# A change to a kernel

A Trainium2 kernel in raw Bass. Each change is traced through the code before it is run; then its result is given, and at the end why.

## The inputs

From the reference program:

~~~python
kernel_name = 'mk_adaln_d1_jaxref_r4_b2f533'
~~~

The reference program's inputs, by name, type and shape:

~~~text
L0_attn_x: float32 [8, 512, 256]
L0_attn_Wq: float32 [256, 256]
L0_attn_bq: float32 [256]
L0_attn_Wk: float32 [256, 256]
L0_attn_bk: float32 [256]
L0_attn_Wv: float32 [256, 256]
L0_attn_bv: float32 [256]
L0_attn_Wo: float32 [256, 256]
L0_attn_bo: float32 [256]
L0_attn_token_positions: int32 [512]
L0_ffn_switch_w: float32 [256, 8]
L0_ffn_switch_b: float32 [8]
L0_ffn_w1: float32 [8, 256, 1024]
L0_ffn_b1: float32 [8, 1024]
L0_ffn_w2: float32 [8, 1024, 256]
L0_ffn_b2: float32 [8, 256]
L0_c: float32 [8, 256]
L0_wmod: float32 [256, 1536]
~~~

## The kernel

This version passes the check below. Parts that the changes do not touch are left out, as marked.

~~~python
import concourse.bass as bass
from concourse import mybir
from contextlib import ExitStack, nullcontext
from math import prod
F32 = mybir.dt.float32
F16 = mybir.dt.float16
BF16 = mybir.dt.bfloat16
I32 = mybir.dt.int32
ALU = mybir.AluOpType
ACT = mybir.ActivationFunctionType
AX = mybir.AxisListType
B, S, D = 8, 512, 256
H = 16
DK = D // H
P = 128
QT = S // P
NT = B * QT
KC = D // P
E, F = 8, 1024
# ... lines 20 to 22 left out
G = H // HG
NU = B * G
# ... lines 25 to 27 left out
SCALE = 1.0 / DK ** 0.5
LN_EPS = 1e-5
ADA_MIN = 0.25
LEAD = 5
# ... lines 32 to 43 left out
EXP_UPTO = [1 + max(i for i, s in enumerate(EXP_SHOTS) if s[0] == kb) for kb in range(QT)]
P_AT = [HG * sum(S - P * k for k in range(kb)) for kb in range(QT + 1)]
# ... lines 46 to 49 left out
def build(nc, x, wq, bq, wk, bk, wv, bv, wo, bo, switch_w, switch_b, w1, b1, w2, b2, c, wmod,
          rope_cos, rope_sin, out):
    with ExitStack() as whole:
        sems = {}
        def sem(name):
            if name not in sems:
# ... lines 56 to 62 stand in the diff
        mod_t = sb("mod_t", [P, 6 * KC, B])
        ident = sb("ident", [P, P])
        ident16 = sb("ident16", [P, P], F16)
        attention_part(nc, sem, x, wq, bq, wk, bk, wv, bv, wo, bo, c, wmod, rope_cos, rope_sin,
                       row_dram, gates_dram, mod_t, ident, ident16)
# ... lines 68 to 83 left out
def attention_part(nc, sem, x, wq, bq, wk, bk, wv, bv, wo, bo, c, wmod, rope_cos, rope_sin,
                   row_dram, gates_dram, mod_t, ident, ident16):
    with ExitStack() as ctx:
        def sb(name, shape, dt=F32):
            return ctx.enter_context(nc.sbuf_tensor(name, shape, dt))
# ... lines 89 to 93 left out
        xr = sb("xr", [P, 2, QT, D])
# ... lines 95 to 100 left out
        h_t = sb("h_t", [P, KC, P])
        rot_a = sb("rot_a", [P, 2 * D])
        rot_b = sb("rot_b", [P, 2 * D])
        rot = sb("rot", [P, 2 * D])
        q_aug = sb("q_aug", [P, 2, QT, H * HW], F16)
        k_aug = sb("k_aug", [P, H * HW], F16)
        q_t = sb("q_t", [P, 2, H // 2, S], F16)
        k_t = sb("k_t", [P, 2, H // 2, S], F16)
        v_sb = sb("v_sb", [P, 2, QT, H, 32])
        prob = sb("prob", [P, 2, P_AT[QT]])
# ... lines 111 to 113 left out
        att = sb("att", [P, 2, QT, D])
        att_t = sb("att_t", [P, KC, P])
        gated = sb("gated", [P, D])
        w_qkv = sb("w_qkv", [P, KC, 3 * D])
        w_o = sb("w_o", [P, KC, D])
# ... lines 119 to 126 stand in the diff
        ps_max, ps_sc = bank_pair("ps_max"), bank_pair("ps_sc")
        ps_pv, ps_nd = bank("ps_pv"), bank("ps_nd")
        nat = prob[:, 0, 0:3 * KC * D].rearrange("p (w c i) -> p w c i", w=3, c=KC)
        nat_o = prob[:, 1, 0:KC * D].rearrange("p (c i) -> p c i", c=KC)
        wmod_sb = prob[:, 0, 1536:1536 + KC * 6 * D].rearrange("p (c n) -> p c n", c=KC)
        c_sb = prob[0:B, 1, 512:512 + D]
# ... lines 133 to 144 stand in the diff
        xr_loaded = [sem("xr_loaded0"), sem("xr_loaded1")]
# ... lines 146 to 163 stand in the diff
        max_ps, max_done, negmax_done = sem("max_ps"), sem("max_done"), sem("negmax_done")
        shift_ps, shift_kept = sem("shift_ps"), sem("shift_kept")
        sc_ps, exp_done, masked = sem("sc_ps"), sem("exp_done"), sem("masked")
        pv_ps, u_kept, den_ps = sem("pv_ps"), sem("u_kept"), sem("den_ps")
        recip_done, att_done = sem("recip_done"), sem("att_done")
        o_ps, gated_done, x1_done = sem("o_ps"), sem("gated_done"), sem("x1_done")
        block = ctx.enter_context(nc.Block())
        def place(n):
            return (n // QT) % 2, n % QT
        def lead_banks(T):
            return (ps_b[:, :], ps_a[:, :]) if T % 2 == (LEAD - 1) % 2 else (ps_sc[:, 1, :], ps_sc[:, 0, :])
        @block.sync
# ... lines 176 to 199 stand in the diff
            def store_x1(b):
                sp.wait_ge(x1_done, QT * (b + 1))
                sp.dma_start(x1_v[b], xr[:, b % 2, :, :]).then_inc(x1_stored[b % 2], 16)
            def load_xr(b):
                sp.wait_ge(x1_stored[b % 2], 16 * (b // 2))
                sp.dma_start(xr[:, b % 2, :, :], x_v[b]).then_inc(xr_loaded[b % 2], 16)
            sp.dma_start(row_dram[:, AT_GATE:AT_GATE + D].rearrange("(b s) d -> b s d", b=B),
                         gates_dram[1].rearrange("(b d) -> b d", b=B)[:, None, :].to_broadcast([B, S, D])).then_inc(gate_rows_saved, 16)
            load_xs(2)
            for b in range(2, B):
                if b + 1 < B:
# ... lines 211 to 213 left out
            for b in range(B - 2, B):
                store_x1(b)
            for half in range(2):
                sp.wait_ge(x1_stored[half], 16 * (B // 2))
            sp.wait_ge(gate_rows_saved, 16)
        @block.gpsimd
        def _(pool):
            nc.gpsimd.memset(ident[:, :], 0.0).then_inc(idents_done, 1)
            nc.gpsimd.memset(ident16[:, :], 0.0).then_inc(idents_done, 1)
            pool.wait_ge(idents_done, 2)
# ... lines 224 to 230 stand in the diff
            nc.gpsimd.memset(k_aug[:, :].rearrange("p (h w) -> p h w", w=HW)[:, :, 3 * DK:3 * DK + 1], 1.0).then_inc(consts_done, 1)
            nc.gpsimd.memset(k_aug[:, :].rearrange("p (h w) -> p h w", w=HW)[:, :, 3 * DK + 1:HW], 0.0).then_inc(consts_done, 1)
# ... lines 233 to 239 stand in the diff
            def rotate(T):
                par, t = place(T)
# ... lines 242 to 260 stand in the diff
                    nc.gpsimd.affine_select(out=tri_w[half, side, :], in_=tri_w[half, side, :], compare_op=ALU.not_equal, fill=1.0,
# ... lines 262 to 268 stand in the diff
                                        pattern=[[0, 2], [0, HW]], channel_multiplier=-1).then_inc(consts_done, 1)
                for side, cols, fill in ((0, slice(0, P), 0.0), (1, slice(0, HW), 1.0), (1, slice(HW, P), 0.0)):
# ... lines 271 to 277 stand in the diff
                    rstd_of(T + 2)
            for U in range(NU):
                T = U + LEAD
                clear_future(U, 0)
                if T < NT:
                    rotate(T)
# ... lines 284 to 291 stand in the diff
            pe.wait_ge(idents_done, 4)
            def weight_transposes(w, ps):
                for ic in range(KC):
                    for oc in range(KC):
                        last = nc.tensor.transpose(ps[:, (ic * KC + oc) * P:(ic * KC + oc + 1) * P],
                                                   w[:, oc, ic * P:(ic + 1) * P], ident[:, :])
                last.then_inc(wt_ps, 1)
            def modulation(first_part, ps):
                for n in range(2 * KC):
                    at = first_part * D + n * P
                    for k in range(KC):
                        last = mm(ps[:, n * B:(n + 1) * B], wmod_sb[:, k, at:at + P], c_t[:, k, :],
                                  start=(n == 0 and k == 0), stop=(k == KC - 1), skip_group_check=True)
                last.then_inc(mod_ps, 1)
            def raw_gates(ps):
                for n, part in enumerate((2, 5)):
                    for k in range(KC):
                        last = mm(ps[0:B, n * D:(n + 1) * D], c_t[:, k, :], wmod_sb[:, k, part * D:(part + 1) * D],
                                  start=(n == 0 and k == 0), stop=(k == KC - 1), skip_group_check=True)
                last.then_inc(gates_ps, 1)
            pe.wait_ge(silu_done, 1)
            for k in range(KC):
                last = nc.tensor.transpose(ps_b[:, k * B:(k + 1) * B], c_silu[:, k * P:(k + 1) * P], ident[0:B, 0:B])
            last.then_inc(ct_ps, 1)
            pe.wait_ge(w_loaded, 48)
            for n, ps in enumerate((ps_sc[:, 0, :], ps_sc[:, 1, :], ps_max[:, 0, :])):
                weight_transposes(nat[:, n, :, :], ps)
# ... lines 319 to 321 left out
            def x_transposes(T, ps, divided=0):
                pe.wait_ge(xhat_done, T + 1)
                ge(pe, att_done, divided)
                for k in range(KC):
                    last = nc.tensor.transpose(ps[:, k * P:(k + 1) * P], xhat[:, k * P:(k + 1) * P], ident[:, :])
                last.then_inc(xt_ps, 1)
            def project_qk(T, k, ps, kept_before):
# ... lines 329 to 343 stand in the diff
                pe.wait_ge(hi_done, 2 * T + 2)
                pe.wait_ge(lo_done, 2 * T + 2)
                pe.wait_ge(row_cleared, T + 1)
                for m in range(H // 2):
                    last = nc.tensor.transpose(ps.bitcast(F16)[:, m * P:(m + 1) * P],
                                               q_aug[:, par, t, m * P:(m + 1) * P], ident16[:, :])
                last.then_inc(aug_ps, 1)
            def k_transposes(T, ps):
                pe.wait_ge(v_kept, T + 1)
                for m in range(H // 2):
                    last = nc.tensor.transpose(ps.bitcast(F16)[:, m * P:(m + 1) * P],
                                               k_aug[:, m * P:(m + 1) * P], ident16[:, :])
                last.then_inc(aug_ps, 1)
            def max_scores(V, s):
                par, g = place(V)
# ... lines 359 to 364 left out
                for m in range(n):
                    pair = 2 * g + first + m
                    for j in range(2):
                        rows = slice(HW * j, HW * (j + 1))
                        mm(ps_max[:, j, m * L:(m + 1) * L], q_t[rows, par, pair, qt * P:(qt + 1) * P],
                           k_t[rows, par, pair, 0:L], start=(m == 0), stop=False, skip_group_check=True)
                for side in range(2):
                    for j in range(2):
                        rows = slice(HW * j, HW * (j + 1))
                        at = L - P + HW * side
                        o = ps_max[:, j, 0:n * L].rearrange("p (m l) -> p m l", m=n)[:, :, at:at + HW]
                        last = mm(o, tri_w[rows, side, :], tri[rows, 0:n, :], start=False, stop=(side == 1),
                                  skip_group_check=True)
                last.then_inc(max_ps, 1)
            def shift_rows(V):
                par, g = place(V)
# ... lines 381 to 388 left out
            def scores(U, s):
                par, g = place(U)
# ... lines 391 to 396 left out
                for m in range(n):
                    pair = 2 * g + first + m
                    for j in range(2):
                        rows = slice(HW * j, HW * (j + 1))
                        last = mm(ps_sc[:, j, m * L:(m + 1) * L], k_t[rows, par, pair, kb * P:(kb + 1) * P],
                                  q_t[rows, par, pair, kb * P:S], start=(m == 0), stop=(m == n - 1),
                                  skip_group_check=True)
                last.then_inc(sc_ps, 1)
            def weigh(U, kb):
                par, g = place(U)
                pe.wait_ge(masked, QT * U + kb + 1)
                L = S - P * kb
                p_kb = prob[:, U % 2, P_AT[kb]:P_AT[kb + 1]].rearrange("p (j m q) -> p j m q", j=2, m=2)
                for m in range(2):
                    for j in range(2):
                        col = 2 * m + j
                        last = mm(ps_pv[32 * col:32 * col + 32, kb * P:S], v_sb[:, par, kb, HG * g + col, :],
                                  p_kb[:, j, m, :], start=(kb == 0), stop=(kb == QT - 1), skip_group_check=True)
# ... lines 415 to 425 left out
            def att_transposes(X, units):
                par, t = place(X)
                pe.wait_ge(att_done, units)
                ge(pe, x1_done, X)
                for k in range(KC):
                    last = nc.tensor.transpose(ps_nd[:, k * P:(k + 1) * P], att[:, par, t, k * P:(k + 1) * P], ident[:, :])
                last.then_inc(att_tp, 1)
# ... lines 433 to 445 stand in the diff
                for k in range(KC):
                    project_qk(T, k, ps_q, T - 1)
                project_v(T, ps_v, T - 1)
                if T + 1 < LEAD:
                    x_transposes(T + 1, ps_pv)
                if T == 0:
                    pe.wait_ge(wo_loaded, 16)
                    weight_transposes(nat_o, ps_max[:, 1, :])
                if T == 1:
# ... lines 455 to 460 stand in the diff
                    k_transposes(T - 1, ps_v)
# ... lines 462 to 468 stand in the diff
            for U in range(NU):
                T, V, X = U + LEAD, U + 1, U - QT
                for s in range(NSHOT):
                    if V < NU:
# ... lines 473 to 485 left out
                    if s == 4:
                        if X >= 0:
                            att_transposes(X, U)
                        weigh(U, 1)
                    if s == 5:
                        if X >= 0:
                            project_out(X)
# ... lines 493 to 498 left out
                        if V < NU:
                            shift_rows(V)
            weigh(NU - 1, 3)
            tokens_first(NU - 1)
            for X in range(NT - QT, NT):
                att_transposes(X, NU)
                project_out(X)
        @block.scalar
        def _(act):
            act.wait_ge(c_loaded, 16)
            nc.scalar.activation(c_exp, c_sb, ACT.Exp, scale=-1.0).then_inc(c_exp_done, 1)
            for n, ps in enumerate((ps_sc[:, 0, :], ps_sc[:, 1, :], ps_max[:, 0, :])):
                act.wait_ge(wt_ps, n + 1)
                nc.scalar.activation(w_qkv[:, :, n * D:(n + 1) * D], ps.rearrange("p (i o) -> p i o", i=KC),
                                     ACT.Copy).then_inc(wt_kept, 1)
            def keep_v(T, ps, after_unit=None):
                par, t = place(T)
# ... lines 516 to 518 left out
                nc.scalar.activation(v_sb[:, par, t, :, 0:DK], ps[:, 0:D].rearrange("p (h d) -> p h d", h=H),
                                     ACT.Copy).then_inc(v_kept, 1)
            def hi_parts(T):
                par, t = place(T)
                act.wait_ge(rot_done, T + 1)
                r = rot[:, :].rearrange("p (w h d) -> p w h d", w=2, h=H)
                q_v = q_aug[:, par, t, :].rearrange("p (h w) -> p h w", w=HW)[:, :, 0:4 * DK]
                q_v = q_v.rearrange("p h (a d) -> p h a d", d=2 * DK)[:, :, :, 0:DK]
                k_v = k_aug[:, :].rearrange("p (h w) -> p h w", w=HW)[:, :, 0:2 * DK].rearrange("p h (a d) -> p h a d", a=2)
                for w, v in ((0, q_v), (1, k_v)):
                    nc.scalar.activation(v, r[:, w, :, None, :].to_broadcast([P, H, 2, DK]), ACT.Copy).then_inc(hi_done, 1)
            def keep_kt(T, ps):
                par, t = place(T)
                act.wait_ge(aug_ps, 2 * T + 2)
                nc.scalar.activation(k_t[:, par, :, t * P:(t + 1) * P],
                                     ps.bitcast(F16).rearrange("p (m q) -> p m q", q=P), ACT.Copy).then_inc(kt_kept, 1)
            def keep_att(X):
                act.wait_ge(att_tp, X + 1)
                nc.scalar.activation(att_t[:, :, :].rearrange("p k m -> p (k m)"), ps_nd[:, 0:KC * P], ACT.Copy).then_inc(att_kept, 1)
            def keep_shift(V):
                par, g = place(V)
# ... lines 540 to 542 left out
            def exps(U, s):
# ... lines 544 to 546 left out
                p_kb = prob[:, U % 2, P_AT[kb]:P_AT[kb + 1]].rearrange("p (j mq) -> p j mq", j=2)
# ... lines 548 to 552 left out
            for T in range(LEAD):
                keep_v(T, lead_banks(T)[1])
                if T == 0:
                    act.wait_ge(wt_ps, 4)
                    nc.scalar.activation(w_o[:, :, :], ps_max[:, 1, :].rearrange("p (i o) -> p i o", i=KC), ACT.Copy).then_inc(wt_kept, 1)
# ... lines 558 to 561 left out
            act.wait_ge(gates_saved, 16)
            keep_shift(0)
            for U in range(NU):
                T, V, X = U + LEAD, U + 1, U - QT
                for s in range(NSHOT):
# ... lines 567 to 572 left out
                    if s == 4 and X >= 0:
                        keep_att(X)
                if T < NT:
                    keep_kt(T, ps_a[:, :])
                if V < NU:
                    keep_shift(V)
            keep_u(NU - 1)
            for X in range(NT - QT, NT):
                keep_att(X)
        @block.vector
        def _(dve):
            done = [0]
            def link(ins):
                done[0] += 1
                ins.then_inc(setup_chain, 1)
                dve.wait_ge(setup_chain, done[0])
            one_plus = mod_s[:, 0, :]
            dve.wait_ge(c_exp_done, 1)
# ... lines 591 to 602 stand in the diff
                nc.vector.tensor_copy(mod_t[:, at:at + KC, :], ps[:, 0:KC * B].rearrange("p (n b) -> p n b", b=B)).then_inc(mod_kept, 1)
                nc.vector.tensor_scalar(mod_t[:, at + KC:at + 2 * KC, :], ps[:, KC * B:2 * KC * B].rearrange("p (n b) -> p n b", b=B),
                                        1.0, None, ALU.add).then_inc(mod_kept, 1)
            def keep_gates():
                dve.wait_ge(gates_ps, 1)
                link(nc.vector.tensor_copy(mod_r, ps_nd[0:B, :].rearrange("p (g d) -> p g d", g=2)))
                link(nc.vector.tensor_scalar(mod_s, mod_r, 0.0, 2.0, ALU.is_ge, ALU.mult))
# ... lines 610 to 617 stand in the diff
                    dve.wait_ge(xs_loaded[par], 16 * (T // (2 * QT) + 1))
                nc.vector.bn_stats(bn[:, :], xs[:, par, t, :]).then_inc(stats_done, 1)
                dve.wait_ge(stats_done, T + 1)
                nc.vector.bn_aggr(mean_var[:, :], bn[:, :]).then_inc(mv_done, 1)
                dve.wait_ge(mv_done, T + 1)
                nc.vector.tensor_scalar(var_eps[:, :], mean_var[:, 1:2], LN_EPS, None, ALU.add).then_inc(var_done, 1)
            def normalise(T):
                par, t = place(T)
                dve.wait_ge(rstd_done, T + 1)
                nc.vector.tensor_scalar(xhat[:, :], xs[:, par, t, :], mean_var[:, 0:1], rstd[:, :],
                                        ALU.subtract, ALU.mult).then_inc(xhat_done, 1)
            def modulate(T, ps):
                b = T // QT
                dve.wait_ge(xt_ps, T + 1)
                for k in range(KC):
                    nc.vector.tensor_scalar(h_t[:, k, :], ps[:, k * P:(k + 1) * P],
                                            mod_t[:, KC + k, b:b + 1], mod_t[:, k, b:b + 1],
                                            ALU.mult, ALU.add).then_inc(ht_done, 1)
            def rope(T, ps):
                t = T % QT
                dve.wait_ge(qk_ps, T + 1)
                qk = ps.rearrange("p (h d) -> p h d", d=DK)
                nc.vector.tensor_tensor(rot_a[:, :].rearrange("p (h d) -> p h d", d=DK), qk,
                                        cos_t[:, t, None, :].to_broadcast([P, 2 * H, DK]), ALU.mult).then_inc(rope_done, 1)
                qk2 = ps.rearrange("p (h d two) -> p h d two", two=2, d=DK // 2)
                b2 = rot_b[:, :].rearrange("p (h d two) -> p h d two", two=2, d=DK // 2)
                s2 = sin_t[:, t, :].rearrange("p (d two) -> p d two", two=2)
                for e in range(2):
                    nc.vector.tensor_tensor(b2[:, :, :, e], qk2[:, :, :, 1 - e],
                                            s2[:, None, :, e].to_broadcast([P, 2 * H, DK // 2]), ALU.mult).then_inc(rope_done, 1)
            def lo_parts(T):
                par, t = place(T)
                dve.wait_ge(hi_done, 2 * T + 2)
                r = rot[:, :].rearrange("p (w h d) -> p w h d", w=2, h=H)
                q_v = q_aug[:, par, t, :].rearrange("p (h w) -> p h w", w=HW)
                k_v = k_aug[:, :].rearrange("p (h w) -> p h w", w=HW)
                nc.vector.tensor_tensor(q_v[:, :, DK:2 * DK], r[:, 0], q_v[:, :, 0:DK], ALU.subtract).then_inc(lo_done, 1)
                nc.vector.tensor_tensor(k_v[:, :, 2 * DK:3 * DK], r[:, 1], k_v[:, :, 0:DK], ALU.subtract).then_inc(lo_done, 1)
            def keep_qt(T, ps):
                par, t = place(T)
                dve.wait_ge(aug_ps, 2 * T + 1)
                nc.vector.tensor_copy(q_t[:, par, :, t * P:(t + 1) * P],
                                      ps.bitcast(F16).rearrange("p (m q) -> p m q", q=P)).then_inc(qt_kept, 1)
            def maxima(V, s):
# ... lines 662 to 665 left out
                nc.vector.tensor_reduce(dst, ps_max[:, :, 0:n * L].rearrange("p j (m l) -> p j m l", m=n),
                                        AX.X, ALU.max).then_inc(max_done, 1)
            def negated(V):
                par, g = place(V)
                dve.wait_ge(max_done, NSHOT * V + NSHOT)
                q_v = q_aug[:, par, :, :].rearrange("p t (h w) -> p t h w", w=HW)
                nc.vector.tensor_scalar(q_v[:, :, HG * g:HG * (g + 1), 3 * DK], row_max[:, V % 2, :, :],
                                        -1.0, None, ALU.mult).then_inc(negmax_done, 1)
            def divide(W):
                par, g = place(W)
                dve.wait_ge(den_ps, W + 1)
                sums = ps_nd[:, :].rearrange("p (t c d) -> p t c d", t=QT, c=HG)
                nc.vector.reciprocal(recip[:, :, :], sums[:, :, :, DK]).then_inc(recip_done, 1)
                dve.wait_ge(recip_done, W + 1)
                nc.vector.tensor_tensor(att[:, par, :, HG * DK * g:HG * DK * (g + 1)].rearrange("p t (c d) -> p t c d", c=HG),
                                        sums[:, :, :, 0:DK], recip[:, :, :, None].to_broadcast([P, QT, HG, DK]),
                                        ALU.mult).then_inc(att_done, 1)
            def residual(X):
                par, t = place(X)
                if t == 0:
                    dve.wait_ge(xr_loaded[par], 16 * (X // (2 * QT) + 1))
# ... lines 687 to 694 stand in the diff
            keep_modulation(0, ps_nd, 1)
            dve.wait_ge(mod_kept, 2)
            dve.wait_ge(rope_loaded, 32)
            modulate(0, ps_pv)
            statistics(1)
            normalise(1)
            for T in range(LEAD):
# ... lines 702 to 704 left out
                if T + 2 <= LEAD:
                    statistics(T + 2)
                if T:
                    keep_qt(T - 1, lead_banks(T - 1)[0])
                if T + 2 <= LEAD:
                    normalise(T + 2)
                if T == 1:
                    keep_modulation(3, ps_max[:, 0, :], 2)
                if T == 2:
                    keep_gates()
                lo_parts(T)
            keep_qt(LEAD - 1, ps_b[:, :])
            modulate(LEAD, ps_nd)
            for s in range(NSHOT):
                maxima(0, s)
            negated(0)
            dve.wait_ge(gates_loaded, 16)
            for U in range(NU):
                T, V, X = U + LEAD, U + 1, U - QT
                for s in range(NSHOT):
                    if V < NU:
                        maxima(V, s)
                    if s == 0 and X > 0:
                        residual(X - 1)
                    if s == 1 and T < NT:
# ... lines 730 to 739 left out
                if V < NU:
# ... lines 741 to 745 left out
            residual(NU - 1 - QT)
            divide(NU - 1)
            for X in range(NT - QT, NT):
                residual(X)
def route_part(nc, sem, row_dram, w1, b1, w2, b2, switch_w, switch_b, logits, mod_t, ident,
               w1_hi, w1_lo, w2_hi, w2_lo, b1_t, b2_parts, token, tile_e, slots, fetch):
    with ExitStack() as ctx:
        def sb(name, shape, dt=F32):
            return ctx.enter_context(nc.sbuf_tensor(name, shape, dt))
# ... lines 755 to 765 left out
        h_t = sb("h_t2", [P, 2, KC, S])
# ... lines 767 to 790 left out
        in_row = h_t[:, :, :, :].rearrange("p a c s -> p (a c s)").bitcast(F16)[:, 0:NT * P].rearrange("p (t r) -> p t r", r=P)
        spare = x1[:, :, :, :].rearrange("p a t d -> p (a t d)").bitcast(F16)
        in_tile = spare[:, 0:NT * NSLOT_T].rearrange("p (t j) -> p t j", j=NSLOT_T)
        parts = spare[:, NT * NSLOT_T:3 * NT * NSLOT_T].rearrange("p (t a j) -> p t a j", a=2, j=NSLOT_T)
        BR = E * D // P
        b2_f, b2_rest, b2_s = sb("b2_f", [BR, P]), sb("b2_rest", [BR, P]), sb("b2_s", [BR, 3, P], BF16)
# ... lines 797 to 817 left out
        def batches(eng, step):
            for u in range(2):
                step(0, u)
            with eng.Fori(1, B // 2 - 1) as i:
                for u in range(2):
                    step(i, u)
            for u in range(2):
                step(B // 2 - 1, u)
        def last(i):
            return isinstance(i, int) and i == B // 2 - 1
# ... lines 828 to 844 left out
        def _(sp):
# ... lines 846 to 849 left out
            sp.dma_start(sw_b[:, :], switch_b.partition_broadcast(P)).then_inc(small_in, 16)
# ... lines 851 to 873 left out
            store_rows(B - 1, 1)
            for c in (2, 3):
                next_chunk(B // 2 - 1, c)
            sp.wait_ge(gate_done, 1)
            sp.dma_start(row_dram[:, AT_P:AT_P + 1].rearrange("(t p) o -> p (t o)", p=P), gate_p,
                         allow_slow_non_contiguous=True).then_inc(gate_saved, 16)
# ... lines 880 to 884 left out
            for u in range(2):
                sp.wait_ge(rows_stored[u], 16 * (B // 2))
        @block.gpsimd
        def _(pool):
# ... lines 889 to 894 left out
            def low_half(e, c, scaled_before):
                pool.wait_ge(raw_scaled[c], scaled_before + 1)
                nc.gpsimd.tensor_tensor(chunk(w1_lo, w2_lo, e, c), staged(c), chunk(w1_hi, w2_hi, e, c),
                                        ALU.subtract).then_inc(w_lo_done[c], 1)
# ... lines 899 to 919 left out
            for u in range(2):
                pool.wait_ge(rows_stored[u], 16 * (B // 2))
# ... lines 922 to 928 left out
        def _(pe):
            mm = nc.tensor.matmul
# ... lines 931 to 938 left out
            def step(i, u):
                b = 2 * i + u
                pe.wait_ge(ht_done, KC * b + KC)
                for t in range(QT):
                    for k in range(KC):
                        at = (t % 2) * D + k * P
                        done = nc.tensor.transpose(ps_row[t // 2][:, at:at + P], h_t[:, u, k, t * P:(t + 1) * P], ident[:, :])
# ... lines 946 to 950 left out
                for t in range(QT):
                    for k in range(KC):
                        done = mm(ps_logit[:, t * E:(t + 1) * E], h_t[:, u, k, t * P:(t + 1) * P], sw[:, k, :],
                                  start=(t == 0 and k == 0), stop=(k == KC - 1), skip_group_check=True)
# ... lines 955 to 961 left out
            mm(ps_rank[:, 0:NT * E], ahead[:, :], flat, start=True, stop=True)
            mm(ps_rank[:, NT * E:2 * NT * E], ones[:, :], flat, start=False, stop=True, skip_group_check=True).then_inc(rank_ps, 1)
            pe.wait_ge(tables_done, 3)
            for T in range(NT):
                done = mm(ps_token[:, 0:2 * NSLOT_T], in_row[:, T, :], parts[:, T, :, :].rearrange("p a j -> p (a j)"),
# ... lines 967 to 999 left out
        def _(dve):
            def statistics(b, par, load_count):
# ... lines 1002 to 1010 left out
                nc.vector.tensor_scalar(var_eps[:, :], mean_var[:, :, 1], LN_EPS, None, ALU.add).then_inc(var, 1)
            def low_rows(b, par):
                for q in range(2):
                    dve.wait_ge(hi_done, 2 * b + q + 1)
                    pair = rows[:, par, 2 * q:2 * q + 2, :]
                    nc.vector.tensor_tensor(pair[:, :, D:2 * D], ps_row[q][:, :].rearrange("p (t d) -> p t d", t=2),
                                            pair[:, :, 0:D], ALU.subtract).then_inc(lo_done, 1)
            def low_half(e, c):
                dve.wait_ge(w_hi_done[c], e + 1)
                nc.vector.scalar_tensor_tensor(out=chunk(w1_lo, w2_lo, e, c), in0=staged(c), scalar=W_SCALE,
                                               in1=chunk(w1_hi, w2_hi, e, c), op0=ALU.mult,
                                               op1=ALU.subtract).then_inc(w_lo_done[c], 1)
            def step(i, u):
                b = 2 * i + u
                dve.wait_ge(rs, b + 1)
                for t in range(QT):
                    nc.vector.tensor_scalar(xhat[:, t, :], x1[:, u, t, :], mean_var[:, t, 0:1], rstd[:, t:t + 1],
                                            ALU.subtract, ALU.mult).then_inc(xh, 1)
# ... lines 1029 to 1035 left out
                for k in range(KC):
                    nc.vector.tensor_scalar(h_t[:, u, k, :], ps_xt[k][:, :],
                                            mod_t[:, 4 * KC + k, bass.ds(b, 1)], mod_t[:, 3 * KC + k, bass.ds(b, 1)],
                                            ALU.mult, ALU.add).then_inc(ht_done, 1)
# ... lines 1040 to 1043 left out
            nc.vector.tensor_tensor(b2_rest[:, :], b2_f[:, :], b2_s[:, 0, :], ALU.subtract).then_inc(b2_mid, 1)
# ... lines 1045 to 1047 left out
            nc.vector.tensor_tensor(b2_f[:, :], b2_rest[:, :], b2_s[:, 1, :], ALU.subtract).then_inc(b2_mid, 1)
# ... lines 1049 to 1051 left out
            low_rows(B - 1, 1)
            low_half(B // 2 - 1, 2)
            done = [0]
            def link(ins):
                done[0] += 1
                ins.then_inc(chain, 1)
                dve.wait_ge(chain, done[0])
            tt, ts, red = nc.vector.tensor_tensor, nc.vector.tensor_scalar, nc.vector.tensor_reduce
            dve.wait_ge(logit_kept, B)
            dve.wait_ge(small_in, 48)
            dve.wait_ge(iotas, 10)
            link(tt(logits[:, :, :], logits[:, :, :], sw_b[:, None, :].to_broadcast([P, NT, E]), ALU.add))
            link(red(top, logits[:, :, :], AX.X, ALU.max))
            top_b = top[:, :, None].to_broadcast([P, NT, E])
            tt(shifted, logits[:, :, :], top_b, ALU.subtract).then_inc(shifted_done, 1)
            link(tt(onehot, logits[:, :, :], top_b, ALU.is_equal))
            link(tt(cum_a, onehot, iota_e, ALU.mult))
            link(red(first, cum_a, AX.X, ALU.min))
            ins = tt(onehot, iota_e, first[:, :, None].to_broadcast([P, NT, E]), ALU.is_equal)
            ins.then_inc(onehot_done, 1)
            dve.wait_ge(exp_done, 1)
            link(red(denom, tmp, AX.X, ALU.add))
            link(nc.vector.reciprocal(prob_max, denom))
            ts(gate_p, prob_max, 1.0 / W_SCALE, None, ALU.mult).then_inc(gate_done, 1)
# ... lines 1076 to 1078 left out
            link(tt(within, within, cum_a, ALU.subtract))
            a, b2_ = cum_a, cum_b
            step = 1
            while step < NT:
                nc.vector.tensor_copy(b2_[:, 0:step, :], a[:, 0:step, :]).then_inc(chain, 1)
                done[0] += 1
                link(tt(b2_[:, step:NT, :], a[:, step:NT, :], a[:, 0:NT - step, :], ALU.add))
                a, b2_ = b2_, a
                step *= 2
            link(tt(jcmp[:, :, :], iota_j[:, None, :].to_broadcast([P, E, NT]),
                    a[:, NT - 1, :, None].to_broadcast([P, E, NT]), ALU.is_lt))
            link(red(tiles_of, jcmp[:, :, :], AX.X, ALU.add))
            ta, tb = tiles_of, tiles_a
            step = 1
            while step < E:
                nc.vector.tensor_copy(tb[:, 0:step], ta[:, 0:step]).then_inc(chain, 1)
                done[0] += 1
                link(tt(tb[:, step:E], ta[:, step:E], ta[:, 0:E - step], ALU.add))
                ta, tb = tb, (tiles_b if ta is tiles_of else ta)
                step *= 2
            link(tt(start_of, ta, tiles_of, ALU.subtract))
            link(ts(start_of, start_of, float(P), None, ALU.mult))
            link(tt(ecmp[:, :, :], iota_i[:, :, None].to_broadcast([P, NSLOT_T, E]), ta[:, None, :].to_broadcast([P, NSLOT_T, E]), ALU.is_ge))
            link(red(expert_f, ecmp[:, :, :], AX.X, ALU.add))
# ... lines 1103 to 1116 left out
            tt(parts[:, :, 0, :], in_tile, tile_no[:, :, None].to_broadcast([P, NT, NSLOT_T]), ALU.mult).then_inc(tables_done, 1)
            ts(parts[:, :, 1, :], in_tile, iota_p[:, :], None, ALU.mult).then_inc(tables_done, 1)
# ... lines 1119 to 1123 left out
            ts(token[:, :], token_f, -float(P), None, ALU.add).then_inc(slots_found, 1)
            for c in (1, 3):
                low_half(E - 1, c)
def expert_part(nc, sem, ident16, w1_hi, w1_lo, w2_hi, w2_lo, b1_t, b2_parts, token, tile_e,
                slots, of_slots, fetch, out):
    with ExitStack() as ctx:
        def sb(name, shape, dt=F32):
            return ctx.enter_context(nc.sbuf_tensor(name, shape, dt))
# ... lines 1132 to 1168 left out
        def _(pe):
            mm = nc.tensor.matmul
# ... lines 1171 to 1247 left out
        def _(dve):
            def halves(j):
                for q in range(2):
# ... lines 1251 to 1255 left out
                    nc.vector.tensor_tensor(hid_lo[:, j % 2, sl, :], hid[:, j % 2, sl, :], hid_hi[:, j % 2, sl, :],
                                            ALU.subtract).then_inc(lo_done, 1)
            def keep_y(j):
                dve.wait_ge(y_ps, j + 1)
                ge(dve, y_stored[j % 2], 16 * (j // 2))
                nc.vector.scalar_tensor_tensor(out=y[:, j % 2, :], in0=ps_y[j % 2][:, 0:D], scalar=slots[:, j % NB, AT_P:AT_P + 1],
                                               in1=slots[:, j % NB, AT_GATE:AT_GATE + D], op0=ALU.mult, op1=ALU.mult).then_inc(gated, 1)
                dve.wait_ge(gated, j + 1)
                nc.vector.tensor_tensor(y[:, j % 2, :], y[:, j % 2, :], slots[:, j % NB, AT_X1:AT_X1 + D],
                                        ALU.add).then_inc(y_kept, 1)
# ... lines 1266 to 1294 left out
~~~

## The check

Each version is built for the chip and then run in the instruction-level simulator with its race detector on. The run must end, and the outputs must be finite and agree with the reference within bounds. A version can fail by a data race, a semaphore race, a deadlock, NaN or inf, wrong values, a read of memory that it has not written, or a refusal by the build. The simulator fills memory that was never written with NaN and refuses most reads of bytes that still belong to an earlier tile.

## Change 1, to the kernel above

~~~diff
--- before.py
+++ after.py
@@ -56,7 +56,7 @@
                 sems[name] = whole.enter_context(nc.semaphore(name))
             return sems[name]
         row_dram = nc.dram_tensor("row_dram", [B * S, ROW], F32, kind="Internal").ap()
-        gates_dram = nc.dram_tensor("gates_dram", [2, B * D], F32, kind="Internal").ap()
+        gates_dram = nc.dram_tensor("gates_dram", [3, B * D], F32, kind="Internal").ap()
         def sb(name, shape, dt=F32):
             return whole.enter_context(nc.sbuf_tensor(name, shape, dt))
         logits = sb("logits", [P, NT, E])
@@ -119,8 +119,11 @@
         gate_a = sb("gate_a", [P, B, D])
         cos_t = sb("cos_t", [P, QT, DK])
         sin_t = sb("sin_t", [P, QT, DK])
-        bias3 = sb("bias3", [3, 4 * D], BF16)
-        ones3 = sb("ones3", [3, P], BF16)
+        bias_qk = sb("bias_qk", [P, 2 * D])
+        rot_bias = sb("rot_bias", [P, QT, 2 * D])
+        bv_t = sb("bv_t", [P, KC])
+        bv_all = sb("bv_all", [P, KC, B])
+        gated_bias = sb("gated_bias", [P, B, D])
         tri_w = sb("tri_w", [P, 2, P], BF16)
         tri = sb("tri", [P, 2, HW], BF16)
         ps_a, ps_b = bank("ps_a"), bank("ps_b")
@@ -133,12 +136,11 @@
         c_exp = prob[0:B, 1, 768:768 + D]
         c_silu = prob[0:B, 1, 1024:1024 + D]
         c_t = prob[:, 1, 1280:1280 + KC * B].rearrange("p (c b) -> p c b", c=KC)
-        mod_r = prob[0:B, 1, 1536:1536 + 2 * D].rearrange("p (g d) -> p g d", g=2)
-        mod_s = prob[0:B, 1, 2048:2048 + 2 * D].rearrange("p (g d) -> p g d", g=2)
-        mod_m = prob[0:B, 1, 2560:2560 + 2 * D].rearrange("p (g d) -> p g d", g=2)
-        BR = 4 * D // 64
-        bias_f = sb("bias_f", [BR, 64])
-        bias_parts = sb("bias_parts", [BR, 3, 64], BF16)
+        mod_all = prob[0:B, 1, 1536:1536 + 3 * D].rearrange("p (g d) -> p g d", g=3)
+        mod_r, mod_c = mod_all[:, 0:2, :], mod_all[:, 2, :]
+        mod_s = prob[0:B, 1, 2304:2304 + 2 * D].rearrange("p (g d) -> p g d", g=2)
+        mod_m = prob[0:B, 1, 2816:2816 + 2 * D].rearrange("p (g d) -> p g d", g=2)
+        bo_rows = prob[0:B, 1, 3328:3328 + D]
         x_v = x.rearrange("b (t p) d -> b p t d", p=P)
         x1_v = row_dram[:, AT_X1:AT_X1 + D].rearrange("(b t p) d -> b p t d", t=QT, p=P)
         xs_loaded = [sem("xs_loaded0"), sem("xs_loaded1")]
@@ -146,18 +148,19 @@
         x1_stored = [sem("x1_stored0"), sem("x1_stored1")]
         w_loaded, wo_loaded, mod_loaded, c_loaded = sem("w_loaded"), sem("wo_loaded"), sem("mod_loaded"), sem("c_loaded")
         bias_loaded, rope_loaded = sem("bias_loaded"), sem("rope_loaded")
-        bias_spread = sem("bias_spread")
+        bias_turned, bv_spread, const_ps, const_added = sem("bias_turned"), sem("bv_spread"), sem("const_ps"), sem("const_added")
         idents_done, consts_done = sem("idents_done"), sem("consts_done")
         wt_ps, wt_kept, c_exp_done, silu_done = sem("wt_ps"), sem("wt_kept"), sem("c_exp_done"), sem("silu_done")
         ct_ps, ct_kept, mod_ps, mod_kept = sem("ct_ps"), sem("ct_kept"), sem("mod_ps"), sem("mod_kept")
         gates_ps, gates_done, gates_saved = sem("gates_ps"), sem("gates_done"), sem("gates_saved")
         gate_rows_saved = sem("gate_rows_saved")
-        gates_loaded, bias_split, setup_chain = sem("gates_loaded"), sem("bias_split"), sem("setup_chain")
+        gates_loaded, setup_chain = sem("gates_loaded"), sem("setup_chain")
         stats_done, rstd_done, xhat_done = sem("stats_done"), sem("rstd_done"), sem("xhat_done")
         mv_done, var_done = sem("mv_done"), sem("var_done")
         xt_ps, ht_done, qk_ps, v_ps = sem("xt_ps"), sem("ht_done"), sem("qk_ps"), sem("v_ps")
         rope_done, rot_done, hi_done, lo_done = (sem("rope_done"), sem("rot_done"), sem("hi_done"),
                                                  sem("lo_done"))
+        rot_summed = sem("rot_summed")
         row_cleared, pv0_ps = sem("row_cleared"), sem("pv0_ps")
         att_tp, att_kept = sem("att_tp"), sem("att_kept")
         v_kept, aug_ps, qt_kept, kt_kept = sem("v_kept"), sem("aug_ps"), sem("qt_kept"), sem("kt_kept")
@@ -176,24 +179,24 @@
         def _(sp):
             sp.dma_start(c_sb, c).then_inc(c_loaded, 16)
             sp.dma_start(xs[:, 0, :, :], x_v[0]).then_inc(xs_loaded[0], 16)
-            for n, b_ in enumerate((bq, bk, bv, bo)):
-                sp.dma_start(bias_f[n * BR // 4:(n + 1) * BR // 4, :], b_.rearrange("(a n) -> a n", n=64)).then_inc(bias_loaded, 16)
             for n, w in enumerate((wq, wk, wv)):
                 sp.dma_start(nat[:, n, :, :], w.rearrange("(c p) i -> p c i", p=P)).then_inc(w_loaded, 16)
             sp.dma_start(wmod_sb, wmod.rearrange("(c p) n -> p c n", p=P)).then_inc(mod_loaded, 16)
             sp.dma_start(cos_t[:, :, :], rope_cos.rearrange("(t p) d -> p t d", p=P)).then_inc(rope_loaded, 16)
             sp.dma_start(sin_t[:, :, :], rope_sin.rearrange("(t p) d -> p t d", p=P)).then_inc(rope_loaded, 16)
             sp.dma_start(nat_o, wo.rearrange("(c p) i -> p c i", p=P)).then_inc(wo_loaded, 16)
-            sp.wait_ge(bias_split, 3)
-            for n in range(3):
-                sp.dma_start(bias3[n:n + 1, :].rearrange("a (r e) -> a r e", e=64), bias_parts[:, n, :]).then_inc(bias_spread, 16)
+            for n, b_ in enumerate((bq, bk)):
+                sp.dma_start(bias_qk[:, n * D:(n + 1) * D], b_.partition_broadcast(P)).then_inc(bias_loaded, 16)
+            sp.dma_start(bv_t[:, :], bv.rearrange("(c p) -> p c", p=P), allow_slow_non_contiguous=True).then_inc(bias_loaded, 16)
+            sp.dma_start(bo_rows, bo.partition_broadcast(B)).then_inc(bias_loaded, 16)
             sp.dma_start(xs[:, 1, :, :], x_v[1]).then_inc(xs_loaded[1], 16)
             for b in range(2):
                 sp.dma_start(xr[:, b, :, :], x_v[b]).then_inc(xr_loaded[b], 16)
             sp.wait_ge(gates_done, 1)
-            sp.dma_start(gates_dram.rearrange("g (b d) -> b g d", b=B), mod_r).then_inc(gates_saved, 16)
+            sp.dma_start(gates_dram.rearrange("g (b d) -> b g d", b=B), mod_all).then_inc(gates_saved, 16)
             sp.wait_ge(gates_saved, 16)
             sp.dma_start(gate_a[:, :, :].rearrange("p b d -> p (b d)"), gates_dram[0].partition_broadcast(P)).then_inc(gates_loaded, 16)
+            sp.dma_start(gated_bias[:, :, :].rearrange("p b d -> p (b d)"), gates_dram[2].partition_broadcast(P)).then_inc(gates_loaded, 16)
             def load_xs(b):
                 sp.wait_ge(xhat_done, QT * (b - 1))
                 sp.dma_start(xs[:, b % 2, :, :], x_v[b]).then_inc(xs_loaded[b % 2], 16)
@@ -224,7 +227,6 @@
             for m in (ident, ident16):
                 nc.gpsimd.affine_select(out=m[:, :], in_=m[:, :], compare_op=ALU.not_equal, fill=1.0, base=0,
                                         pattern=[[-1, P]], channel_multiplier=1).then_inc(idents_done, 1)
-            nc.gpsimd.memset(ones3[:, :], 1.0).then_inc(consts_done, 1)
             nc.gpsimd.memset(neg_half[:, :], -0.5).then_inc(consts_done, 1)
             for half in range(2):
                 nc.gpsimd.memset(q_aug[:, half, :, :].rearrange("p t (h w) -> p (t h) w", w=HW)[:, :, 3 * DK:HW], 0.0).then_inc(consts_done, 1)
@@ -233,7 +235,7 @@
             v_rows = v_sb[:, :, :, :, :].rearrange("p a t h o -> p (a t h) o")
             nc.gpsimd.memset(v_rows[:, :, DK:DK + 1], 1.0).then_inc(consts_done, 1)
             nc.gpsimd.memset(v_rows[:, :, DK + 1:32], 0.0).then_inc(consts_done, 1)
-            pool.wait_ge(consts_done, 8)
+            pool.wait_ge(consts_done, 7)
             def rstd_of(T):
                 pool.wait_ge(var_done, T + 1)
                 nc.gpsimd.tensor_tensor(rstd[:, :], var_eps[:, :], neg_half[:, :], ALU.pow).then_inc(rstd_done, 1)
@@ -242,19 +244,47 @@
                 pool.wait_ge(rope_done, 3 * T + 3)
                 ge(pool, hi_done, 2 * T)
                 ge(pool, lo_done, 2 * T)
-                nc.gpsimd.tensor_tensor(rot[:, :], rot_a[:, :], rot_b[:, :], ALU.add).then_inc(rot_done, 1)
+                nc.gpsimd.tensor_tensor(rot[:, :], rot_a[:, :], rot_b[:, :], ALU.add).then_inc(rot_summed, 1)
+                pool.wait_ge(rot_summed, T + 1)
+                nc.gpsimd.tensor_tensor(rot[:, :], rot[:, :], rot_bias[:, t, :], ALU.add).then_inc(rot_done, 1)
                 q_v = q_aug[:, par, t, :].rearrange("p (h w) -> p h w", w=HW)
                 nc.gpsimd.memset(q_v[:, :, 3 * DK:3 * DK + 1], 0.0).then_inc(row_cleared, 1)
+            def turn_bias(t):
+                heads = bias_qk[:, :].rearrange("p (h d) -> p h d", d=DK)
+                spare = rot[:, :]
+                nc.gpsimd.tensor_tensor(spare.rearrange("p (h d) -> p h d", d=DK), heads,
+                                        cos_t[:, t, None, :].to_broadcast([P, 2 * H, DK]), ALU.mult).then_inc(bias_turned, 1)
+                turned = rot_bias[:, t, :].rearrange("p (h d two) -> p h d two", two=2, d=DK // 2)
+                pairs = bias_qk[:, :].rearrange("p (h d two) -> p h d two", two=2, d=DK // 2)
+                sines = sin_t[:, t, :].rearrange("p (d two) -> p d two", two=2)
+                for e in range(2):
+                    nc.gpsimd.tensor_tensor(turned[:, :, :, e], pairs[:, :, :, 1 - e],
+                                            sines[:, None, :, e].to_broadcast([P, 2 * H, DK // 2]), ALU.mult).then_inc(bias_turned, 1)
+                pool.wait_ge(bias_turned, 4 * t + 3)
+                nc.gpsimd.tensor_tensor(rot_bias[:, t, :], rot_bias[:, t, :], spare, ALU.add).then_inc(bias_turned, 1)
+                pool.wait_ge(bias_turned, 4 * t + 4)
+            def add_const(X):
+                par, t = place(X)
+                if t == 0:
+                    pool.wait_ge(xr_loaded[par], 16 * (X // (2 * QT) + 1))
+                if X == 0:
+                    pool.wait_ge(gates_loaded, 32)
+                nc.gpsimd.tensor_tensor(xr[:, par, t, :], xr[:, par, t, :], gated_bias[:, X // QT, :], ALU.add).then_inc(const_added, 1)
             def clear_future(U, kb):
                 pool.wait_ge(exp_done, NSHOT * U + EXP_UPTO[kb])
                 diag = prob[:, U % 2, P_AT[kb]:P_AT[kb + 1]].rearrange("p (h q) -> p h q", h=HG)[:, :, 0:P]
                 nc.gpsimd.affine_select(out=diag, in_=diag, compare_op=ALU.is_ge, fill=0.0, base=0,
                                         pattern=[[0, HG], [1, P]], channel_multiplier=-1).then_inc(masked, 1)
             rstd_of(0)
+            pool.wait_ge(bias_loaded, 64)
+            pool.wait_ge(rope_loaded, 32)
+            turn_bias(0)
             rstd_of(1)
+            for t in range(1, QT):
+                turn_bias(t)
             nc.gpsimd.memset(tri_w[:, :, :], 0.0).then_inc(consts_done, 1)
             nc.gpsimd.memset(tri[:, :, :], 0.0).then_inc(consts_done, 1)
-            pool.wait_ge(consts_done, 10)
+            pool.wait_ge(consts_done, 9)
             for j in range(2):
                 half = slice(HW * j, HW * (j + 1))
                 for side in range(2):
@@ -262,7 +292,7 @@
                                             base=HW * side, pattern=[[-1, P]], channel_multiplier=1).then_inc(consts_done, 1)
                 nc.gpsimd.affine_select(out=tri[half, :, :], in_=tri[half, :, :], compare_op=ALU.is_ge, fill=NEG, base=0,
                                         pattern=[[0, 2], [-1, HW]], channel_multiplier=1).then_inc(consts_done, 1)
-            pool.wait_ge(consts_done, 16)
+            pool.wait_ge(consts_done, 15)
             for j in range(2):
                 half = slice(HW * j, HW * (j + 1))
                 nc.gpsimd.affine_select(out=tri[half, :, :], in_=tri[half, :, :], compare_op=ALU.is_ge, fill=NEG, base=HW - 2,
@@ -271,7 +301,7 @@
                     n = cols.stop - cols.start
                     nc.gpsimd.affine_select(out=tri_w[half, side, cols], in_=tri_w[half, side, cols], compare_op=ALU.is_ge, fill=fill,
                                             base=HW - 2, pattern=[[0, n]], channel_multiplier=-1).then_inc(consts_done, 1)
-            pool.wait_ge(consts_done, 24)
+            pool.wait_ge(consts_done, 23)
             for T in range(LEAD):
                 rotate(T)
                 if T + 2 <= LEAD:
@@ -284,8 +314,12 @@
                 if T + 1 < NT:
                     rstd_of(T + 1)
                 clear_future(U, 1)
+                if U >= QT - 2 and U - QT + 2 < NT:
+                    add_const(U - QT + 2)
                 clear_future(U, 2)
                 clear_future(U, 3)
+            for X in range(NU - QT + 2, NT):
+                add_const(X)
         @block.tensor
         def _(pe):
             mm = nc.tensor.matmul
@@ -329,15 +363,13 @@
                 if k == 0:
                     pe.wait_ge(ht_done, KC * T + KC)
                     ge(pe, qt_kept, kept_before)
-                    mm(ps, ones3[:, :], bias3[:, 0:2 * D], start=True, stop=False)
-                last = mm(ps, h_t[:, k, :], w_qkv[:, k, 0:2 * D], start=False, stop=(k == KC - 1))
+                last = mm(ps, h_t[:, k, :], w_qkv[:, k, 0:2 * D], start=(k == 0), stop=(k == KC - 1))
                 if k == KC - 1:
                     last.then_inc(qk_ps, 1)
             def project_v(T, ps, kept_before):
                 ge(pe, kt_kept, kept_before)
-                mm(ps[:, 0:D], ones3[:, :], bias3[:, 2 * D:3 * D], start=True, stop=False)
                 for k in range(KC):
-                    last = mm(ps[:, 0:D], h_t[:, k, :], w_qkv[:, k, 2 * D:3 * D], start=False, stop=(k == KC - 1))
+                    last = mm(ps[:, 0:D], h_t[:, k, :], w_qkv[:, k, 2 * D:3 * D], start=(k == 0), stop=(k == KC - 1))
                 last.then_inc(v_ps, 1)
             def q_transposes(T, ps):
                 par, t = place(T)
@@ -433,13 +465,17 @@
             def project_out(X):
                 pe.wait_ge(att_kept, X + 1)
                 o = ps_nd[:, KC * P:KC * P + D]
-                mm(o, ones3[:, :], bias3[:, 3 * D:4 * D], start=True, stop=False, skip_group_check=True)
                 for k in range(KC):
-                    last = mm(o, att_t[:, k, :], w_o[:, k, :], start=False, stop=(k == KC - 1), skip_group_check=True)
+                    last = mm(o, att_t[:, k, :], w_o[:, k, :], start=(k == 0), stop=(k == KC - 1), skip_group_check=True)
                 last.then_inc(o_ps, 1)
+            def constant_row(ps):
+                pe.wait_ge(wt_kept, 4)
+                pe.wait_ge(bv_spread, 1)
+                for k in range(KC):
+                    last = mm(ps[0:B, 0:D], bv_all[:, k, :], w_o[:, k, :], start=(k == 0), stop=(k == KC - 1))
+                last.then_inc(const_ps, 1)
             x_transposes(0, ps_pv)
-            pe.wait_ge(consts_done, 8)
-            pe.wait_ge(bias_spread, 48)
+            pe.wait_ge(consts_done, 7)
             pe.wait_ge(wt_kept, 3)
             for T in range(LEAD):
                 ps_q, ps_v = lead_banks(T)
@@ -455,6 +491,7 @@
                     modulation(3, ps_max[:, 0, :])
                 if T == 2:
                     raw_gates(ps_nd)
+                    constant_row(ps_max[:, 1, :])
                 if T:
                     ps_q, ps_v = lead_banks(T - 1)
                     q_transposes(T - 1, ps_q)
@@ -462,7 +499,7 @@
             q_transposes(LEAD - 1, ps_b[:, :])
             k_transposes(LEAD - 1, ps_a[:, :])
             x_transposes(LEAD, ps_nd)
-            pe.wait_ge(consts_done, 24)
+            pe.wait_ge(consts_done, 23)
             for s in range(NSHOT):
                 max_scores(0, s)
             shift_rows(0)
@@ -591,12 +628,6 @@
             link(nc.vector.tensor_scalar(c_exp, c_exp, 1.0, None, ALU.add))
             link(nc.vector.reciprocal(one_plus, c_exp))
             nc.vector.tensor_tensor(c_silu, c_sb, one_plus, ALU.mult).then_inc(silu_done, 1)
-            dve.wait_ge(bias_loaded, 64)
-            for n in range(3):
-                nc.vector.tensor_copy(bias_parts[:, n, :], bias_f[:, :]).then_inc(bias_split, 1)
-                if n < 2:
-                    dve.wait_ge(bias_split, n + 1)
-                    link(nc.vector.tensor_tensor(bias_f[:, :], bias_f[:, :], bias_parts[:, n, :], ALU.subtract))
             def keep_modulation(first_part, ps, count):
                 dve.wait_ge(mod_ps, count)
                 at = first_part * KC
@@ -610,8 +641,10 @@
                 link(nc.vector.tensor_scalar(mod_m, mod_r, -1.0, None, ALU.mult))
                 link(nc.vector.tensor_tensor(mod_m, mod_m, mod_r, ALU.max))
                 link(nc.vector.tensor_scalar(mod_m, mod_m, ADA_MIN, None, ALU.max))
-                nc.vector.scalar_tensor_tensor(out=mod_r, in0=mod_s, scalar=-1.0, in1=mod_m, op0=ALU.add,
-                                               op1=ALU.mult).then_inc(gates_done, 1)
+                link(nc.vector.scalar_tensor_tensor(out=mod_r, in0=mod_s, scalar=-1.0, in1=mod_m, op0=ALU.add, op1=ALU.mult))
+                dve.wait_ge(const_ps, 1)
+                link(nc.vector.tensor_tensor(mod_c, ps_max[0:B, 1, 0:D], bo_rows, ALU.add))
+                nc.vector.tensor_tensor(mod_c, mod_c, mod_r[:, 0, :], ALU.mult).then_inc(gates_done, 1)
             def statistics(T):
                 par, t = place(T)
                 if t == 0:
@@ -687,8 +720,11 @@
                 dve.wait_ge(o_ps, X + 1)
                 nc.vector.tensor_tensor(gated[:, :], ps_nd[:, KC * P:KC * P + D], gate_a[:, X // QT, :], ALU.mult).then_inc(gated_done, 1)
                 dve.wait_ge(gated_done, X + 1)
+                dve.wait_ge(const_added, X + 1)
                 nc.vector.tensor_tensor(xr[:, par, t, :], xr[:, par, t, :], gated[:, :], ALU.add).then_inc(x1_done, 1)
             statistics(0)
+            dve.wait_ge(bias_loaded, 64)
+            nc.vector.tensor_copy(bv_all[:, :, :], bv_t[:, :, None].to_broadcast([P, KC, B])).then_inc(bv_spread, 1)
             dve.wait_ge(ct_ps, 1)
             nc.vector.tensor_copy(c_t, ps_b[:, 0:KC * B].rearrange("p (c b) -> p c b", c=KC)).then_inc(ct_kept, 1)
             normalise(0)
~~~

### Trace

1. Hunks in order.
 - `gates_dram` grows from 2 to 3 rows.
 - `bias3` and `ones3` go. `bias_qk`, `rot_bias`, `bv_t`, `bv_all` and `gated_bias` arrive.
 - The scratch in `prob[0:B, 1, ...]` is laid out again, with `mod_all`, `mod_s`, `mod_m` and `bo_rows`.
 - Semaphores: `bias_spread` and `bias_split` go. `bias_turned`, `bv_spread`, `const_ps`, `const_added` and `rot_summed` come.
 - SP: four new bias loads, three-row gate save, and a second DMA on `gates_loaded`.
 - Pool: `consts_done` thresholds drop by one; a second add in `rotate`; `turn_bias`; `add_const`.
 - PE: bias matmuls go, `start` moves to k == 0, and `constant_row` writes `ps_max` bank 1.
 - DVE: bias split removed, `mod_c` computed, `bv_all` spread, `residual` waits on `const_added`.

2. Scratch overlap. With HG = 4, `P_AT[4]` = 4·(512+384+256+128) = 5120 columns. Half 1 holds `nat_o` 0:512, `c_sb` 512:768, `c_exp` to 1024, `c_silu` to 1280, `c_t` 1280:1296, `mod_all` 1536:2304, `mod_s` 2304:2816, `mod_m` 2816:3328, `bo_rows` 3328:3584. All are disjoint. Exps into half 1 come after `act.wait_ge(gates_saved, 16)`, which follows `gates_done`, which follows the last read of `bo_rows`.

3. `consts_done`: `neg_half` 1, `q_aug` 2, `k_aug` 2, `v_rows` 2 give 7. The `tri` memsets give 9, the first loop 2·3 gives 15, and the second 2·4 gives 23. The four new thresholds match.

4. Bias loads. `bias_loaded` gets bq, bk, bv and bo, 4·16 = 64. Pool and DVE both wait 64, the full total, so no partial count is read. SP issues them with no earlier wait, so the removed `bias_split` wait leaves nothing unguarded.

5. `turn_bias`. Each t adds 3, waits `4 * t + 3`, adds 1, waits `4 * t + 4`: 3 and 4 for t = 0, 15 and 16 for t = 3. `rot` as spare is reused only after the wait. `rotate(0)` writes `rot` after count 16. The two `e` writes interleave without overlap, and `rope_loaded` 32 guards cos and sin. The arithmetic mirrors `rope`, which is linear, so adding the turned bias afterwards is equivalent.

6. `rotate`: the sum into `rot` increments `rot_summed`, Pool waits `T + 1`, then the in-place add raises `rot_done`. Readers wait `rot_done`, now attached to the later add. For T = 4 the wait is 5. `rot_a` is read before `rot_done`, so its reuse is no earlier than it was.

7. Does removing the bias matmul leave a group unopened? `start=(k == 0)` in `project_qk`, `project_v` and `project_out` replaces the earlier `start=True` at the same place on the same bank, with k = 1 accumulating. The Trainium skill's PSUM page asks the first matmul of a group to clear the bits; each does.

8. `constant_row(ps_max[:, 1, :])` at T = 2. The earlier content, transposed wo, is read by ACT before `wt_kept` 4; PE waits 4. `bv_all` is guarded by `bv_spread`. Operands are [128, 8] and [128, 256], output [8, 256]. Softmax weights sum to one, so bv·wo + bo is the right constant. DVE waits `const_ps`, and `link` waits for the add. The first `max_scores(0, s)` follows `q_transposes(LEAD - 1, ...)`, which waits `lo_done` 10 from `lo_parts(4)`, after `keep_gates`. The bank is free by then. PE's work up to there needs nothing from DVE past `keep_gates`, so no cycle.

9. `mod_c`. `mod_r` is linked before it is read; `gates_done` is on the last multiply; SP then saves `mod_all`. Row 0 stays the attention gate, row 1 the second gate, row 2 the gated constant. The two reloads follow `sp.wait_ge(gates_saved, 16)`.

10. `add_const`: at U = 2 it does X = 0, at U = 31 X = 29, and the tail does 30 and 31, all 32. At U = 4b + 2 it waits for the `xr` load of batch b, which needs `residual(4b - 5)`, met at U = 4b. `residual(X)` waits `const_added` X + 1 before its in-place add. No cycle shows; lines 211 to 213 are left out.

11. `gates_loaded`. Two DMAs now raise it, `gate_a` then `gated_bias`, with no wait between:
 `gates_dram[0].partition_broadcast(P)).then_inc(gates_loaded, 16)`
 `gates_dram[2].partition_broadcast(P)).then_inc(gates_loaded, 16)`.
 Pool waits 32, the full total. DVE still has `dve.wait_ge(gates_loaded, 16)` before its unit loop. Can 16 be made of increments other than those of `gate_a`? The DMA page says completion is not FIFO per issuing engine, and that two DMAs in flight on one semaphore can meet a wait with a mix of their increments. So 8 + 8, or `gated_bias` alone, can satisfy it.

12. Is the read of `gate_a` then truly unordered? `residual(0)` multiplies by `gate_a` after `o_ps` 1. That follows `att_transposes(0, 4)`, which needs `att_done` 4, hence unit 2's masks. Pool issues `clear_future(2, 2)` after `add_const(0)`, which waited 32. So the bytes are probably ordered through Pool, and a plain data race is unlikely. The DVE wait at 16 itself remains ambiguous, whatever happens to the data later.

13. Space: net growth is about 15.5 KiB per partition (`bias_qk` 2 KiB, `rot_bias` 8, `gated_bias` 8, less about 3). The printed attention buffers come to roughly 170 KiB against about 208. The full total cannot be formed.

14. Weighing. The counts, banks, scratch and arithmetic close. The one fault is the stale threshold of 16 on a semaphore fed by two unordered DMAs. Every other DMA wait printed takes a full total or is gated by an earlier wait. The forecast is a semaphore race at `dve.wait_ge(gates_loaded, 16)`; the data path through Pool makes wrong values or a data race less likely.

Verdict before the run: it fails with a semaphore race (chance of passing: 20 in 100).

### Result

The version failed with a semaphore race.

~~~text
SemaphoreRace: DVE (I-6452) waits for semaphore $130 gates_loaded >= 16, which can be met by SP (I-71) (incremented it to 16) and also by SP (I-72) (incremented it to 32): on hardware the wait may pass after either.
~~~

## Trying a fix

Step 11 found this fault. I-71 and I-72 are the SP loads of `gate_a` and `gated_bias`, each adding 16 to `gates_loaded` ($130). I-6452 is DVE's old wait for 16, which either load can meet. It must count both, 32, as Pool's wait already does.

~~~diff
--- before.py
+++ after.py
@@ -755,5 +755,5 @@
                 maxima(0, s)
             negated(0)
-            dve.wait_ge(gates_loaded, 16)
+            dve.wait_ge(gates_loaded, 32)
             for U in range(NU):
                 T, V, X = U + LEAD, U + 1, U - QT
~~~

Two DMAs raise `gates_loaded`, so 32 is its final total and no mix of partial increments can reach it. SP issues both after `gates_saved`, with nothing from DVE's unit loop before them, so the longer wait adds no cycle. The other printed waits on changed semaphores take matching totals. The remaining risk is a second fault hidden behind this one, in wrong values, the space total or left-out lines. Chance of passing: 88 in 100.

The patched version passed the check.

The pass confirms that the wait at 32 removes the reported semaphore race and that no second fault shows in the check; the patched version was not run on a chip. The patch cures the fault and keeps the whole change. DVE now enters its unit loop only after `gated_bias` has landed as well, although its own read needs only `gate_a`. No other printed wait needs mending.

## Why change 1 failed

A wait on a semaphore raised by two DMAs in flight proves that one of them has landed only at their full total. The message shows the rule, and the Trainium skill's DMA page supports it. Before the change the `gate_a` load alone raised `gates_loaded`, so 16 was its full total.

Stale data on a chip is unlikely here, by the Pool chain of step 12; some of its links are left out, and no chip run was made.

The trace in hindsight. The forecast was right. Step 11 decided it: two DMAs, one semaphore, a DVE wait at 16 of 32.

Step 8: "PE's work up to there needs nothing from DVE past `keep_gates`" is false if "there" is the first `max_scores`; by the step's own words PE waits for `lo_done` 10, raised in `lo_parts(4)`, after `keep_gates`. It holds up to `constant_row`.

Step 13: "about 15.5 KiB" should be 18504 − 2944 = 15560 bytes, 15.2 KiB before any padding.

Steps 10, 12 and 13 rested partly on left-out lines. Step 12 named the Pool chain correctly. The patched version, with the same buffers and scheme, settles the doubts about space, scratch and cycles for the check.

To carry over. When a change adds a second DMA to an existing semaphore, find every wait on that semaphore and recount its threshold. A wait left at the old total can be met by either DMA, unless the second DMA's increment is ordered after that wait or after the first DMA's increments; here it is ordered after neither.
